# A change to a kernel

A Trainium2 kernel in raw Bass. Each change is traced through the code before it is run; then its result is given, and at the end why.

## The inputs

The reference program's inputs, by name, type and shape:

~~~text
L0_attn_a_x: float32 [8, 512, 128]
L0_attn_a_Wq: float32 [128, 128]
L0_attn_a_Wk: float32 [128, 128]
L0_attn_a_Wv: float32 [128, 128]
L0_attn_a_Wo: float32 [128, 128]
L0_attn_b_W_attn: float32 [384, 128]
L0_attn_b_W_out: float32 [128, 128]
L0_ffn_Ws: float32 [128, 8]
L0_ffn_bs: float32 [8]
L0_ffn_Wg: float32 [8, 128, 344]
L0_ffn_Wu: float32 [8, 128, 344]
L0_ffn_Wd: float32 [8, 344, 128]
L1_attn_a_Wk: float32 [128, 1024]
L1_attn_a_Wv: float32 [128, 1024]
L1_attn_a_Wq: float32 [128, 1024]
L1_attn_a_Wbeta: float32 [128, 16]
L1_attn_a_Wout: float32 [1024, 128]
L1_attn_b_Wq: float32 [128, 128]
L1_attn_b_Wk: float32 [128, 128]
L1_attn_b_Wv: float32 [128, 128]
L1_attn_b_Wp: float32 [128, 128]
L1_attn_b_bp: float32 [128]
L1_attn_b_rel_embed: float32 [256, 128]
L1_ffn_gate_w: float32 [8, 128]
L1_ffn_down_w: float32 [8, 64, 128]
L1_ffn_down_b: float32 [8, 64]
L1_ffn_up_w: float32 [8, 128, 64]
L1_ffn_up_b: float32 [8, 128]
~~~

## The kernel

This version passes the check below. Parts that the changes do not touch are left out, as marked.

~~~python
from contextlib import ExitStack
import concourse.bass as bass
from concourse import mybir
F32 = mybir.dt.float32
BF16 = mybir.dt.bfloat16
ACT = mybir.ActivationFunctionType
ALU = mybir.AluOpType
AX = mybir.AxisListType
P = 128
T = 512
NT = T // P
H = 16
# ... lines 13 to 53 left out
LAYERS = ["attn_a", "moe_1", "attn_b", "moe_2", "lin_attn", "adapter_1", "rel_attn", "adapter_2"]
CALLS = 2 * len(LAYERS)
def build(nc, a_x, a_wq, a_wk, a_wv, a_wo, b_wattn, b_wout, m_ws, m_bs, m_wg, m_wu, m_wd,
# ... lines 57 to 65 left out
    with ExitStack() as ctx:
# ... lines 67 to 79 left out
        before = sb("before", [P, E, E])
# ... lines 81 to 106 left out
        xs = [sb(f"x_{n}", [P, NT, P]) for n in "ab"]
# ... lines 108 to 210 left out
        x_in = [sem(f"x_{n}_loaded") for n in "ab"]
        x_out = sem("x_stored")
        step = sem("vector_step")
        x_done = sem("layer_done")
        normed = sem("norm_stats")
        rstd_ok = sem("norm_rstd")
        xn_ok = sem("norm_rows")
        xn_T = sem("norm_transposed")
        xnT_ok = sem("norm_columns")
# ... lines 220 to 317 left out
        ended = sem("turn_ended")
        turn_sems = range(step.num, ended.num + 1)
        x_rows = a_x.rearrange("b (t p) d -> b p t d", p=P)
# ... lines 321 to 345 left out
            (wout_l[:, :, :], l_wout.rearrange("(c p) d -> p c d", p=P)),
        ]
        @block.sync
        def _(sp):
            with nc.allow_non_contiguous_dma(reason="biases by partition"):
                for dst, src in loads:
                    sp.dma_start(dst, src).then_inc(loaded, 16)
            for m in range(2):
                sp.dma_start(xs[m][:, :, :], x_rows[m]).then_inc(x_in[m], 16)
            for dst, src in expert_loads:
# ... lines 356 to 367 stand in the diff
                sp.sem_clear(turn_sems)
                sp.nop().then_inc(started, 1)
                sp.wait_ge(x_out, 32 * b + 32)
                if not last:
                    sp.dma_start(xs[1][:, :, :], x_rows[2 * b + 3]).then_inc(x_in[1], 16)
            with sp.Fori(0, B // 2 - 1) as b:
                turn(b, False)
            turn(B // 2 - 1, True)
        def attn_call(n):
            return n + 2 * (n // 2)
        def moe_call(n):
            return n + 2 + 2 * (n // 2)
        def lin_call(n):
            return n + 8
        def adapter_call(n):
            return n + 10 + 2 * (n // 2)
        def rel_call(n):
            return n + 12
        def column_head(c):
            return (c + 2) % G4
        def pad_bank(i):
            return (3, 7, 4, 5)[i % 4]
        def row_bank(entry):
            what, i = entry
            if (what, i) == ("max", GROUPS - 1) or what == "heads" and i >= GROUPS - 2:
                return 6
            if (what, i) == ("heads", GROUPS - 3):
                return 0
# ... lines 396 to 403 stand in the diff
            pool_norm(eng, attn_call(2 * p + 1))
            for c in range(JOBS):
                g, hh, j = c // ROWS4, column_head(c), c % ROWS4 // G4
                eng.wait_ge(s_exp, JOBS * p + c + 1)
                v = prob4[:, g % 2, hh, C_COL[j]:C_COL[j] + P]
                if j == 2:
                    v = bass.AP(v.tensor, v.offset, [list(v.ap[0]), [C_COL[3] - C_COL[2], 2], [1, P]])
                eng.affine_select(out=v, in_=v, compare_op=ALU.is_ge, fill=0.0, base=0,
                                  pattern=[[0, 2], [1, P]] if j == 2 else [[1, P]],
                                  channel_multiplier=-1).then_inc(s_keep, 1)
                if c == WIDE + 1:
                    pool_norm(eng, moe_call(2 * p))
# ... lines 416 to 421 left out
        def pool_rel(eng, n):
# ... lines 423 to 432 left out
            for c in range(P // IC):
# ... lines 434 to 436 left out
                for b in (0, 4, 7, 8):
                    v = sc[:, :, b, IC * c:IC * c + IC]
                    eng.affine_select(out=v, in_=v, compare_op=ALU.is_gt, fill=0.0, base=IC * c,
                                      pattern=[[0, H], [1, IC]],
                                      channel_multiplier=-1).then_inc(r_diag, 1)
        def pool_lin(eng, n):
            eng.wait_ge(x_done, 2 * lin_call(n))
# ... lines 444 to 464 left out
        def _(eng):
# ... lines 466 to 468 left out
            for o in (keep_ge, head_of, pair_of, before):
                eng.memset(o if o is ones_row else o[...], 1.0).then_inc(zeroed, 1)
# ... lines 471 to 476 left out
            for m in (ident, identb):
                eng.affine_select(out=m[:, :], in_=m[:, :], compare_op=ALU.not_equal, fill=1.0, base=0,
                                  pattern=[[-1, P]], channel_multiplier=1).then_inc(const, 1)
            eng.affine_select(out=mask_kq[:, :], in_=mask_kq[:, :], compare_op=ALU.is_ge, fill=MASKED, base=0,
                              pattern=[[1, P]], channel_multiplier=-1).then_inc(const, 1)
            eng.affine_select(out=keep_ge[:, :], in_=keep_ge[:, :], compare_op=ALU.is_ge, fill=0.0, base=0,
                              pattern=[[-1, P]], channel_multiplier=1).then_inc(const, 1)
            eng.affine_select(out=before[:, :, :], in_=before[:, :, :], compare_op=ALU.is_gt, fill=0.0, base=0,
                              pattern=[[1, E], [-1, E]], channel_multiplier=0).then_inc(const, 1)
            n_const = 5
            for spread, of_slot in ((spread_q, Q_PART), (spread_k, K_PART)):
                for slot, x_part in enumerate(of_slot):
                    v = spread[:, x_part, :, :, slot, :]
                    eng.affine_select(out=v, in_=v, compare_op=ALU.not_equal, fill=1.0, base=0,
# ... lines 491 to 494 left out
            eng.affine_select(out=v, in_=v, compare_op=ALU.is_ge, fill=MASKED, base=0,
                              pattern=[[-1, P]], channel_multiplier=1).then_inc(const, 1)
            n_const += 1
            for hh in range(G4):
                eng.wait_ge(const, n_const)
                eng.affine_select(out=k_one[:, :], in_=k_one[:, :], compare_op=ALU.not_equal, fill=1.0,
                                  base=-(32 * hh + HD), pattern=[[0, 1]],
                                  channel_multiplier=1).then_inc(const, 1)
                n_const += 1
            for tab, n, width in ((head_of, H, HD), (pair_of, 2, DM)):
                eng.affine_select(out=tab[:, :], in_=tab[:, :], compare_op=ALU.is_ge, fill=0.0, base=0,
                                  pattern=[[-width, n]], channel_multiplier=1).then_inc(const, 1)
                n_const += 1
                eng.wait_ge(const, n_const)
                eng.affine_select(out=tab[:, :], in_=tab[:, :], compare_op=ALU.is_gt, fill=0.0, base=width,
# ... lines 510 to 518 stand in the diff
                pool_attn(eng, 1)
                for n in range(2, 4):
                    pool_norm(eng, moe_call(n) + 1)
                for n in range(2):
                    pool_norm(eng, lin_call(n) + 1)
                    pool_lin(eng, n)
                for n in range(2):
                    pool_norm(eng, adapter_call(n) + 1)
# ... lines 527 to 535 stand in the diff
            if w == 0:
                eng.wait_ge(a_qst, H // 2 * n + at + 1)
            elif at < 2:
                eng.wait_ge(a_kst, 2 * n + at + 1)
            else:
                eng.wait_ge(a_ksa, (H // 2 - 2) * n + at - 1)
# ... lines 542 to 548 stand in the diff
            eng.activation(qk_part(0, 0), bank(0), ACT.Copy, scale=scale).then_inc(a_hi, 1)
            eng.wait_ge(a_proj, 3 * n + 2)
            eng.activation(qk_part(1, 0), bank(1), ACT.Copy).then_inc(a_hi, 1)
            for w in range(2):
                eng.wait_ge(a_res, 2 * n + w + 1)
                eng.activation(qk_part(w, 1), res[:, w, :], ACT.Copy).then_inc(a_mid, 1)
        def act_stack(eng, n, w, at):
            i = spread_job(w, at)
            eng.wait_ge(a_spread, H * n + i + 1)
            eng.activation((q_st, k_st)[w][:, at, :], bank(spread_bank(i)),
                           ACT.Copy).then_inc((a_qst, a_ksa)[w], 1)
# ... lines 560 to 564 left out
        def act_attn(eng, p, scale):
# ... lines 566 to 578 left out
            for c in range(JOBS):
# ... lines 580 to 587 left out
                for what, i in BEHIND.get(c + LEAD, []):
                    if what == "norm":
                        act_norm(eng, attn_call(2 * p + 1), row_bank((what, i)))
# ... lines 591 to 594 left out
                if c == HOOK + 2:
                    act_norm(eng, moe_call(2 * p), 0)
# ... lines 597 to 599 left out
        def act_moe(eng, n):
            eng.wait_ge(m_lgd, n + 1)
            eng.activation(ex[:, :, :], lgd[:, :, :], ACT.Exp).then_inc(m_ex, 1)
            for i in range(E * NF):
# ... lines 604 to 608 left out
                if i == 6 * NF - 1:
                    act_norm(eng, moe_call(n) + 1, 7)
        def act_lin(eng, n):
# ... lines 612 to 618 left out
            for i in range(2 * NC2):
# ... lines 620 to 627 left out
                if i == NC2 + 3:
                    act_norm(eng, lin_call(n) + 1, 7)
# ... lines 630 to 649 left out
                i.then_inc(l_sts, 1)
                if c >= 2:
                    columns(c - 2)
            columns(NC2 - 2)
            columns(NC2 - 1)
        def act_adapter(eng, n):
            eng.wait_ge(d_lgs, n + 1)
            eng.activation(d_ex[:, :], d_lg[:, :], ACT.Exp, bias=d_negm[:, 0:1],
                           accum_out=d_z[:, 0:1]).then_inc(d_exs, 1)
            for k in range(KD):
                eng.wait_ge(d_dn, KD * n + k + 1)
# ... lines 661 to 668 stand in the diff
            act_stack(eng, n, 0, 1)
            for i in range(P // 8):
                q8 = slice(8 * i, 8 * i + 8)
                eng.wait_ge(r_rel_ok, 2 * (P // 8) * n + 2 * i + 2)
                v = bank((2 * i + 1) % 4).rearrange("p (i t h) -> p h t i", i=8, t=NT)
                eng.activation(sc[:, :, 1:10:4, q8], v[:, :, 1:4, :], ACT.Copy)
                eng.activation(sc[:, :, 3, q8], v[:, :, 3, :], ACT.Copy).then_inc(r_odd, 1)
                eng.wait_ge(r_even, P // 8 * n + i + 1)
                v = bank((2 * i) % 4).rearrange("p (i t h) -> p h t i", i=8, t=NT)
                eng.activation(sc[:, :, 2:7:4, q8], v[:, :, 2:4, :], ACT.Copy).then_inc(r_late, 1)
                if i % 4 == 2 and i // 2 + 1 < H // 2:
# ... lines 680 to 695 left out
            for i in range(1, PAIRS + 2):
# ... lines 697 to 699 left out
                if i == PAIRS + 1:
                    act_norm(eng, rel_call(n) + 1, 0)
                if i <= PAIRS:
                    exps(2 * i - 2)
                if i >= 2:
                    columns(2 * i - 3)
                if i >= 4 and i % 2 == 0:
                    group_columns(eng, n, NG * (4 + n) + i // 2 - 2, 7, a_pv, NG * n + i // 2 - 1)
            group_columns(eng, n, NG * (5 + n) - 1, 7, a_pv, NG * (n + 1))
            eng.wait_ge(a_oT, 4 + n + 1)
            eng.activation(xnTs[n % 2][:, :], bank(0), ACT.Copy).then_inc(a_oTs, 1)
# ... lines 711 to 718 stand in the diff
                act_attn(eng, 1, float(P) ** -0.5)
                for n in range(2, 4):
                    act_moe(eng, n)
                for n in range(2):
                    act_lin(eng, n)
                for n in range(2):
                    act_adapter(eng, n)
                for n in range(2):
                    act_rel(eng, n)
# ... lines 728 to 746 stand in the diff
                m = eng.matmul(bank(2)[:, P * t:P * t + P], xnT[:, P * t:P * t + P], w[:, 2, :],
                               start=True, stop=True)
            m.then_inc(a_proj, 1)
        def pe_spread(eng, n, step):
            w2 = step % 2
            places = [2 * (step // 2), 2 * (step // 2) + 1]
            if step >= 2:
                wait_stacked(eng, n, w2, places[1] - 2)
            for x_part in range(3):
                if step < 2:
# ... lines 757 to 759 left out
                    m = eng.matmul(bank(spread_bank(spread_job(w2, at))), spread,
                                   qk_part(w2, x_part), start=(x_part == 0), stop=(x_part == 2))
                    if x_part == 2:
                        m.then_inc(a_spread, 1)
        def group_rows(eng, who, at, bk):
            xnT = xnTs[who]
            eng.wait_ge(a_cols, at + 1)
            for t in range(NT):
                m = eng.transpose(bank(bk)[:, P * t:P * t + P], xnT[:, P * t:P * t + P], ident[:, :])
            m.then_inc(a_rows, 1)
# ... lines 770 to 776 stand in the diff
            fill(eng, 3, 2)
            out = [bank(4 + t // 2)[:, P * (t % 2):P * (t % 2) + P] for t in range(NT)]
            if bias is not None:
                for t in range(NT):
                    eng.matmul(out[t], ones_row, bias, start=(t % 2 == 0), stop=False, skip_group_check=True)
            eng.wait_ge(a_oTs, n + 1)
            for t in range(NT):
                m = eng.matmul(out[t], xnT[:, P * t:P * t + P], w_out, start=bias is None, stop=True,
                               skip_group_check=True)
                if t % 2 == 1:
# ... lines 787 to 792 left out
        def pe_attn(eng, p, w):
            def wait_place(entry):
                if PLACE[entry] < 4:
                    return
                what, i = PLACES[PLACE[entry] - 4]
                if what == "max":
                    eng.wait_ge(s_shift, GROUPS * p + i + 1)
                elif what == "heads":
                    eng.wait_ge(a_o, GROUPS * p + i + 1)
                elif what == "row":
                    eng.wait_ge(s_max, JOBS * p + i + 1)
# ... lines 804 to 810 stand in the diff
                    eng.wait_ge(a_oTs, 2 * p + 1)
                elif what == "out":
                    eng.wait_ge(x_done, 2 * attn_call(2 * p) + 2)
            def project(i):
                if i >= 2 * NG:
                    bk = row_bank(("project", i))
                    wait_place(("project", i))
                else:
                    bk = pad_bank(i)
                    if i >= 4:
                        eng.wait_ge(p_st, 2 * GROUPS * p + i - 3)
                    elif i >= 2 and attn_call(2 * p) > 0:
                        eng.wait_ge(x_done, 2 * attn_call(2 * p))
# ... lines 824 to 886 left out
            def weigh_group(g, keys):
                last = min(keys[-1], 2)
                eng.wait_ge(s_keep, JOBS * p + ROWS4 * g + G4 * (last + 1))
# ... lines 890 to 913 left out
                wait_place(("out", 0))
                eng.wait_ge(a_oTs, 2 * p + 1)
                for t in range(NT):
                    m = eng.matmul(bank(bk)[:, P * t:P * t + P], xnTs[0][:, P * t:P * t + P], w[:, 1, :],
                                   start=True, stop=True)
                    if t % 2 == 1:
                        m.then_inc(a_y, 1)
            def behind(what, i):
                if what == "norm":
                    wait_place((what, i))
# ... lines 924 to 930 stand in the diff
                    project_values(1, row_bank((what, i)))
                elif what == "out_columns":
# ... lines 933 to 939 stand in the diff
                    for k in range(3 * (i // 2), 3 * (i // 2) + 3):
                        score_rows(k)
            eng.wait_ge(p_st, 2 * GROUPS * p + 6)
            project_values(0, 7)
            for k in range(3 * NG, JOBS + LEAD):
                if k < JOBS:
                    score_rows(k)
                idle = (k + 2) % G4
                if 2 * NG + 2 <= k < LEAD - 2 and idle != 1:
                    eng.wait_ge(p_st, 2 * GROUPS * p + 5 + idle)
                    fill_strip(idle, pad_bank(idle))
                g, at = (k - LEAD) // ROWS4, (k - LEAD) % ROWS4
                if k >= LEAD:
                    score_columns(k - LEAD)
                    if k - LEAD == HOOK:
                        pe_norm(eng, moe_call(2 * p), 0)
# ... lines 956 to 959 left out
                        max_columns(k // ROWS4 - 1)
                    if g >= 1:
                        head_rows(g - 1)
                for what, i in BEHIND.get(k, []):
                    behind(what, i)
                if k >= LEAD and at == 10:
                    weigh_group(g, [0, 1])
            weigh_group(GROUPS - 1, [2, 3])
            head_rows(GROUPS - 1)
            pe_out(eng, 2 * p + 1, attn_call(2 * p + 1), w[:, 1, :], None)
# ... lines 970 to 976 stand in the diff
            def down(e):
                eng.wait_ge(m_h, NF * (E * n + e + 1))
                if e >= 2:
                    eng.wait_ge(m_acc, E * n + e - 1)
                for t in range(NT):
                    for j, (_, w) in enumerate(FT):
                        m = eng.matmul(bank(4 + e % 2)[:, P * t:P * t + P],
                                       hidden[0:w, e % 2, j, P * t:P * t + P], wd[0:w, e, j, :],
                                       start=(j == 0), stop=(j == NF - 1))
                m.then_inc(m_y, 1)
            for e in range(E):
# ... lines 988 to 992 left out
                               start=True, stop=True).then_inc(m_g, 1)
                    if i >= 2:
                        eng.wait_ge(m_h, E * NF * n + i - 1)
                    eng.matmul(bank(2 + i % 2)[0:w, :], wu[:, e, f0:f0 + w], xnT[:, :],
                               start=True, stop=True).then_inc(m_u, 1)
                if e == 5:
                    pe_norm(eng, moe_call(n) + 1, 7)
                if e >= 1:
                    down(e - 1)
            down(E - 1)
# ... lines 1003 to 1009 stand in the diff
            m.then_inc(l_bz, 1)
            def sum_squares(i):
                eng.wait_ge(l_sqr, NC2 * n + i + 1)
                if i == 0:
                    eng.wait_ge(l_be, n + 1)
                for t in range(NT):
                    at = NT * H + H * t + 2 * i
                    m = eng.matmul(bank(6)[:, at:at + 2], l_sq[:, i % 2, P * t:P * t + P], pair_of[:, :],
                                   start=True, stop=True)
                m.then_inc(l_ss, 1)
# ... lines 1020 to 1028 left out
            for i in range(2 * NC2):
# ... lines 1030 to 1033 left out
                if i == NC2:
                    eng.wait_ge(x_done, 2 * lin_call(n))
                if i == NC2 + 2:
                    pe_norm(eng, lin_call(n) + 1, 7)
                if i >= NC2 and i % 2 == 1:
                    key_rows((i - NC2) // 2)
                if i % 2 == 1 and i >= 3:
                    sum_squares(i // 2 - 1)
            for i in range(NC2):
                if i < NT:
                    key_rows(NT + i)
                if i == 0:
                    sum_squares(NC2 - 1)
                if i >= 2:
                    eng.wait_ge(l_vr, NC2 * n + i - 1)
# ... lines 1049 to 1055 stand in the diff
                    eng.wait_ge(l_wts, 2 * NC2 * n + 2 * c)
                else:
                    eng.wait_ge(l_qk, 2 * NC2 * n + 2 * NC2)
                for t in range(NT):
                    for r in range(2):
                        m = eng.matmul(bank(r)[:, P * t:P * t + P], l_kT[64 * r:64 * r + 64, c, P * t:P * t + P],
                                       l_qT[64 * r:64 * r + 64, c, P * t:P * t + P], start=True, stop=True)
                        if t == NT - 1:
                            m.then_inc(l_sc, 1)
            def states(c):
                eng.wait_ge(l_vks, NC2 * n + c + 1)
# ... lines 1067 to 1083 left out
                    o = bank(4 + c % 2)[:, P * t:P * t + P]
                    for r in range(2):
                        m = eng.matmul(o[:, DM * r:DM * r + DM], l_wt[:, c % 2, r, t, :],
                                       l_vk[:, t, P * c + DM * r:P * c + DM * r + DM],
                                       start=(r == 0), stop=(t == NT - 1 and r == 1), skip_group_check=True)
                    if t < NT - 1:
                        m = eng.matmul(o, l_qT[:, c, P * t:P * t + P], l_st[:, c % 2, t, :],
                                       start=False, stop=True, skip_group_check=True)
                m.then_inc(l_o, 1)
            def transposes(c):
                eng.wait_ge(l_os, NC2 * n + c + 1)
# ... lines 1095 to 1101 stand in the diff
            for c in range(NC2 + 3):
                if c < NC2:
                    scores(c)
                    states(c)
                if c >= NC2:
                    fill(eng, 2, (6, 3, 3)[c - NC2])
                if 1 <= c <= NC2:
                    outputs(c - 1)
                if c >= 3:
                    transposes(c - 3)
            eng.wait_ge(l_oTs, NC2 * n + NC2)
            for t in range(NT):
                for c in range(NC2):
                    m = eng.matmul(bank(2 + t // 2)[:, P * (t % 2):P * (t % 2) + P], l_kT[:, c, P * t:P * t + P],
                                   wout_l[:, c, :], start=(c == 0), stop=(c == NC2 - 1))
                if t % 2 == 1:
# ... lines 1118 to 1124 stand in the diff
                eng.matmul(bank(k), downT[:, k, :], xnT[:, :], start=True, stop=True).then_inc(d_dn, 1)
                if k == 0:
                    eng.wait_ge(d_pool, n + 1)
                    eng.matmul(bank(6)[:, 0:E], pool_rep[:, :], gateT[:, :], start=True,
                               stop=True).then_inc(d_gate_ok, 1)
            fill(eng, 5, 12)
            eng.wait_ge(d_ws, n + 1)
            eng.transpose(bank(6)[0:E, 0:P], d_w[:, :], ident[:, :]).then_inc(d_wTp, 1)
            fill(eng, 4, 6)
            eng.wait_ge(d_hs, KD * (n + 1))
            if adapter_call(n) + 1 < CALLS:
                pe_norm(eng, adapter_call(n) + 1, 0)
            eng.wait_ge(d_ups, n + 1)
            for t in range(NT):
                o = bank(4 + t // 2)[:, P * (t % 2):P * (t % 2) + P]
                for k in range(KD):
                    m = eng.matmul(o, d_hid[:, k, P * t:P * t + P], d_up[:, k, :], start=(k == 0), stop=(k == KD - 1))
                if t % 2 == 1:
                    m.then_inc(d_y, 1)
# ... lines 1144 to 1149 stand in the diff
            eng.wait_ge(a_res, 2 * n + 2)
            eng.wait_ge(a_v, 4 + n + 1)
            pe_spread(eng, n, 0)
            pe_spread(eng, n, 1)
            for i in range(P // 8):
                for par in range(2):
                    k = 2 * i + par
                    if i >= 2:
                        eng.wait_ge((r_even, r_odd)[par], i - 1)
                    if i >= 2 and par == 0:
                        eng.wait_ge(r_late, P // 8 * n + i - 1)
# ... lines 1161 to 1173 left out
            def qk(p, j):
# ... lines 1175 to 1177 left out
                else:
                    wait_stacked(eng, n, 0, H // 2 - 1)
                    wait_stacked(eng, n, 1, H // 2 - 1)
                    fill(eng, 7, 4)
# ... lines 1182 to 1228 left out
            for i in range(PAIRS + 2):
# ... lines 1230 to 1235 left out
                if i < 2:
                    fill(eng, 7, (10, 4)[i])
                if i < PAIRS:
                    qk(i, 1)
                if i < 2:
                    fill(eng, 7, (6, 4)[i])
                if i >= 2:
                    columns(2 * i - 4)
                if i == PAIRS + 1:
                    pe_norm(eng, rel_call(n) + 1, 0)
# ... lines 1246 to 1253 left out
            weigh(NG - 1)
            group_rows(eng, n, NG * (5 + n) - 1, 7)
            pe_out(eng, 4 + n, rel_call(n), w[:, 3, :], bp_row)
        @block.tensor
        def _(eng):
            eng.wait_ge(loaded, 16 * len(loads))
            eng.wait_ge(const, CONSTS)
            for n in range(NSTAGE):
                m = eng.transpose(bank(n // 4)[:, P * (n % 4):P * (n % 4) + P], stage[:, n, :], ident[:, :])
                if n % 4 == 3 or n == NSTAGE - 1:
# ... lines 1264 to 1273 stand in the diff
                pe_attn(eng, 1, w_b)
                for n in range(2, 4):
                    pe_moe(eng, n)
                for n in range(2):
                    pe_lin(eng, n)
                for n in range(2):
                    pe_adapter(eng, n)
                for n in range(2):
                    pe_rel(eng, n, w_r)
                for n in range(2, 4):
# ... lines 1284 to 1290 stand in the diff
            def link(ins):
                steps[0] += 1
                ins.then_inc(step, 1)
                eng.wait_ge(step, steps[0])
# ... lines 1295 to 1309 stand in the diff
                        m = eng.bn_aggr(moments[:, t, :], stats[:, t, :])
                    else:
# ... lines 1312 to 1318 stand in the diff
            def add_to_x(bk, done, n):
                x = xs[n % 2]
                for i in range(2):
                    eng.wait_ge(done, 2 * n + i + 1)
                    tiles = slice(2 * i, 2 * i + 2)
                    eng.tensor_tensor(x[:, tiles, :], x[:, tiles, :],
                                      bank(bk + i)[:, 0:2 * P].rearrange("p (t d) -> p t d", t=2),
                                      ALU.add).then_inc(x_done, 1)
            def copy_values(bk):
                eng.tensor_copy(values[:, :, :, 0:HD], bank(bk).rearrange("p (t h d) -> p t h d", t=NT, h=H))\
# ... lines 1329 to 1356 left out
            def attn(p, loaded_x=None):
# ... lines 1358 to 1382 left out
                for k in range(JOBS + 3):
# ... lines 1384 to 1388 left out
                    if k == 15:
                        norm_stats(attn_call(2 * p + 1), loaded_x)
                    if k == 19:
                        norm_rows(attn_call(2 * p + 1))
# ... lines 1393 to 1396 left out
                    for entry in BEHIND.get(k, []):
# ... lines 1398 to 1400 left out
                        if entry[0] == "out":
                            eng.wait_ge(a_y, 2 * (2 * p + 1))
                            eng.tensor_tensor(xs[0][:, :, :], xs[0][:, :, :],
                                              bank(row_bank(entry)).rearrange("p (t d) -> p t d", t=NT),
                                              ALU.add).then_inc(x_done, 2)
                norm_stats(moe_call(2 * p))
                norm_rows(moe_call(2 * p))
# ... lines 1408 to 1410 left out
            def moe(n):
                x = xs[n % 2]
# ... lines 1413 to 1433 left out
                def add(e):
# ... lines 1435 to 1444 left out
                    if e == E - 1:
                        eng.wait_ge(m_acc, E * (n + 1))
                        eng.nop().then_inc(x_done, 2)
                for e in range(E):
                    for j, (_, w) in enumerate(FT):
# ... lines 1450 to 1456 left out
                        if (e, j) == (4, 0):
                            norm_rows(moe_call(n) + 1)
                    if e >= 1:
                        add(e - 1)
                    if e == 3:
                        norm_stats(moe_call(n) + 1)
                add(E - 1)
            def lin(n):
# ... lines 1465 to 1467 left out
                norm_stats(lin_call(n) + 1)
                norm_rows(lin_call(n) + 1)
# ... lines 1470 to 1529 left out
                inverse_norms(1)
                scale_values(0)
                scale_values(1)
                for c in range(NC2):
                    mask_scores(c)
                    if c + 2 < NC2:
                        scale_values(c + 2)
                    sum_states(c)
                    if c == 0:
                        inverse_norms(0)
                    if c >= 1:
# ... lines 1541 to 1549 stand in the diff
                if adapter_call(n) + 1 < CALLS:
                    norm_stats(adapter_call(n) + 1)
                eng.wait_ge(d_gate_ok, n + 1)
                link(eng.tensor_copy(d_lg[:, :], bank(6)[:, 0:E]))
                eng.tensor_reduce(d_negm[:, 0:1], d_lg[:, :], AX.X, ALU.max, negate=True).then_inc(d_lgs, 1)
                if adapter_call(n) + 1 < CALLS:
                    norm_rows(adapter_call(n) + 1)
                mine = d_lg[:, :].unsqueeze(2).to_broadcast([P, E, E])
                other = d_lg[:, :].unsqueeze(1).to_broadcast([P, E, E])
                link(eng.tensor_tensor(d_eq[:, :, :], other, mine, ALU.is_equal))
                link(eng.tensor_tensor(d_eq[:, :, :], d_eq[:, :, :], before[:, :, :], ALU.mult))
                link(eng.tensor_tensor(d_gt[:, :, :], other, mine, ALU.is_gt))
                link(eng.tensor_tensor(d_gt[:, :, :], d_gt[:, :, :], d_eq[:, :, :], ALU.add))
                link(eng.tensor_reduce(d_rank[:, :], d_gt[:, :, :], AX.X, ALU.add))
                eng.wait_ge(d_exs, n + 1)
                link(eng.scalar_tensor_tensor(out=d_w[:, :], in0=d_rank[:, :], scalar=2.0, in1=d_ex[:, :],
                                              op0=ALU.is_lt, op1=ALU.mult))
                link(eng.tensor_reduce(d_s[:, 0:1], d_w[:, :], AX.X, ALU.add))
                link(eng.scalar_tensor_tensor(out=d_s[:, 0:1], in0=d_z[:, 0:1], scalar=1e-8, in1=d_s[:, 0:1],
                                              op0=ALU.mult, op1=ALU.add))
                link(eng.reciprocal(d_s[:, 0:1], d_s[:, 0:1]))
                eng.tensor_scalar(d_w[:, :], d_w[:, :], d_s[:, 0:1], None, ALU.mult).then_inc(d_ws, 1)
                eng.wait_ge(d_ws, n + 1)
                link(eng.tensor_scalar(d_w4[:, :], d_w[:, 0:E:2], pair_of[:, 0:1], None, ALU.mult))
                link(eng.scalar_tensor_tensor(out=d_w4[:, :], in0=d_w[:, 1:E:2], scalar=pair_of[:, 1:2],
                                              in1=d_w4[:, :], op0=ALU.mult, op1=ALU.add))
# ... lines 1576 to 1581 stand in the diff
                eng.wait_ge(d_based, n + 1)
                add_to_x(4, d_y, n)
            def rel(n):
                parts_of_qk(n, float(HD) ** -0.5)
                def mask(c):
                    if c == 0:
                        eng.wait_ge(r_shift, n + 1)
                        eng.wait_ge(a_lo, 2 * n + 2)
                    if c >= 2:
                        eng.wait_ge(r_rel_ok, 2 * (P // 8) * n + 2 * (IC // 8) * (c - 1))
                    mask_q(eng, c, 0).then_inc(r_qm, 1)
# ... lines 1593 to 1632 left out
                for i in range(PAIRS + 2):
# ... lines 1634 to 1647 left out
                    if i == PAIRS:
                        norm_stats(rel_call(n) + 1)
                        norm_rows(rel_call(n) + 1)
# ... lines 1651 to 1668 left out
                              ALU.subtract).then_inc(set_up, 1)
            eng.wait_ge(set_up, 2)
            eng.tensor_copy(relT[:, 1, 0:2 * P], rel_res[:, :])
            eng.tensor_copy(relT[:, 1, 2 * P:3 * P], rel_res[:, 0:P])
            eng.tensor_copy(downT[:, 0:2, :], b4[2][:, 2:4, :]).then_inc(weights, 1)
            eng.tensor_copy(downT[:, 2:4, :], b4[3][:, 0:2, :])
            eng.tensor_copy(upT[:, 0:2, :], b4[3][:, 2:4, :]).then_inc(weights, 1)
            eng.tensor_copy(upT[:, 2:4, :], b4[4][:, 0:2, :]).then_inc(weights, 1)
            eng.wait_ge(stage_T, (NSTAGE + 3) // 4 + 1)
            eng.tensor_copy(gateT[:, :], bank(6)[:, 0:E]).then_inc(set_up, 1)
            eng.wait_ge(set_up, 3)
# ... lines 1680 to 1689 stand in the diff
                attn(1)
                for n in range(2, 4):
                    moe(n)
                for n in range(2):
                    lin(n)
                for n in range(2):
# ... lines 1696 to 1705 stand in the diff
        'L1_attn_b_Wv', 'L1_attn_b_Wp', 'L1_attn_b_bp', 'L1_attn_b_rel_embed', 'L1_ffn_gate_w',
        'L1_ffn_down_w', 'L1_ffn_down_b', 'L1_ffn_up_w', 'L1_ffn_up_b']
def kernel(**inputs):
    import numpy as _np
    import concourse.bacc as _bacc
    from concourse import mybir as _mybir
    from concourse.bass_utils import run_bass_kernel_spmd as _run
    nc = _bacc.Bacc("TRN2", target_bir_lowering=False, num_devices=1)
    arrays, args = {}, []
    for name in _INS:
        a = _np.ascontiguousarray(inputs[name])
# ... lines 1717 to 1723 left out
~~~

## The check

Each version is built for the chip and then run in the instruction-level simulator with its race detector on. The run must end, and the outputs must be finite and agree with the reference within bounds. A version can fail by a data race, a semaphore race, a deadlock, NaN or inf, wrong values, a read of memory that it has not written, or a refusal by the build. The simulator fills memory that was never written with NaN and refuses most reads of bytes that still belong to an earlier tile.

## Change 1, to the kernel above

~~~diff
--- before.py
+++ after.py
@@ -356,12 +356,14 @@
                 sp.dma_start(dst, src).then_inc(experts_in, 16)
             for dst, src in lin_loads:
                 sp.dma_start(dst, src).then_inc(lin_in, 16)
+            sp.wait_ge(ended, 4)
+            sp.sem_clear(turn_sems)
+            sp.nop().then_inc(started, 1)
             def turn(b, last):
                 sp.wait_ge(x_done, 2 * CALLS - 2)
                 sp.dma_start(out_rows[2 * b], xs[0][:, :, :]).then_inc(x_out, 16)
-                if not last:
-                    sp.wait_ge(x_out, 32 * b + 16)
-                    sp.dma_start(xs[0][:, :, :], x_rows[2 * b + 2]).then_inc(x_in[0], 16)
+                sp.wait_ge(x_out, 32 * b + 16)
+                sp.dma_start(xs[0][:, :, :], x_rows[0 if last else 2 * b + 2]).then_inc(x_in[0], 16)
                 sp.wait_ge(x_done, 2 * CALLS)
                 sp.dma_start(out_rows[2 * b + 1], xs[1][:, :, :]).then_inc(x_out, 16)
                 sp.wait_ge(ended, 4)
@@ -396,8 +398,10 @@
             return (0, 1, 2, 6)[PLACE[entry] % 4]
         def column_bank(c):
             return 3 + c % 3 if c < WIDE else 1 + (c - WIDE) % 5
+        def norm_number(j):
+            return max(j - 1, 0)
         def pool_norm(eng, j):
-            eng.wait_ge(normed, 12 * j + 12)
+            eng.wait_ge(normed, 12 * norm_number(j) + 12)
             eng.tensor_tensor(rstd[:, :], rstd[:, :], half[:, 0:1].to_broadcast([P, NT]),
                               ALU.pow).then_inc(rstd_ok, 1)
         def pool_attn(eng, p):
@@ -510,9 +514,11 @@
                                   pattern=[[width, n]], channel_multiplier=-1).then_inc(const, 1)
                 n_const += 1
             assert n_const == CONSTS
+            pool_norm(eng, 0)
+            eng.nop().then_inc(ended, 1)
+            eng.wait_ge(started, 1)
             with eng.Fori(0, B // 2) as b:
                 eng.memset(max_tile[:, :, :, :], 0.0).then_inc(s_zero, 1)
-                pool_norm(eng, 0)
                 pool_attn(eng, 0)
                 for n in range(2):
                     pool_norm(eng, moe_call(n) + 1)
@@ -527,9 +533,10 @@
                 for n in range(2):
                     pool_rel(eng, n)
                     pool_norm(eng, rel_call(n) + 1)
-                pool_norm(eng, adapter_call(2) + 1)
+                for n in range(2, 4):
+                    pool_norm(eng, adapter_call(n) + 1)
                 eng.nop().then_inc(ended, 1)
-                eng.wait_ge(started, b + 1)
+                eng.wait_ge(started, b + 2)
         def spread_job(w, at):
             return 4 * (at // 2) + 2 * w + at % 2
         def wait_stacked(eng, n, w, at):
@@ -542,7 +549,7 @@
         def spread_bank(i):
             return 4 + i % 4
         def act_norm(eng, j, bk):
-            eng.wait_ge(xn_T, j + 1)
+            eng.wait_ge(xn_T, norm_number(j) + 1)
             eng.activation(xnTs[j % 2][:, :], bank(bk), ACT.Copy).then_inc(xnT_ok, 1)
         def act_parts(eng, n, scale):
             eng.wait_ge(a_proj, 3 * n + 1)
@@ -661,8 +668,7 @@
                 eng.activation(d_hid[:, k, :], bank(k), ACT.Gelu, bias=down_b[:, k:k + 1]).then_inc(d_hs, 1)
             eng.wait_ge(d_wTp, n + 1)
             eng.activation(d_wT[0:E, :], bank(6)[0:E, 0:P], ACT.Copy).then_inc(d_wTs, 1)
-            if adapter_call(n) + 1 < CALLS:
-                act_norm(eng, adapter_call(n) + 1, 0)
+            act_norm(eng, adapter_call(n) + 1, 0)
         def act_rel(eng, n):
             act_parts(eng, n, float(HD) ** -0.5)
             act_stack(eng, n, 0, 0)
@@ -711,8 +717,10 @@
         @block.scalar
         def _(eng):
             eng.wait_ge(weights, 6)
+            act_norm(eng, 0, 6)
+            eng.nop().then_inc(ended, 1)
+            eng.wait_ge(started, 1)
             with eng.Fori(0, B // 2) as b:
-                act_norm(eng, 0, 6)
                 act_attn(eng, 0, float(HD) ** -0.5)
                 for n in range(2):
                     act_moe(eng, n)
@@ -728,19 +736,19 @@
                 for n in range(2, 4):
                     act_adapter(eng, n)
                 eng.nop().then_inc(ended, 1)
-                eng.wait_ge(started, b + 1)
+                eng.wait_ge(started, b + 2)
         def fill(eng, bk, count):
             moving = relT[:, :, :].rearrange("p a b -> p (a b)")[:, 0:T]
             for _ in range(count):
                 eng.matmul(bank(bk), identb[:, :], moving, start=True, stop=True)
         def pe_norm(eng, j, bk):
             for t in range(NT):
-                eng.wait_ge(xn_ok, 4 * j + t + 1)
+                eng.wait_ge(xn_ok, 4 * norm_number(j) + t + 1)
                 m = eng.transpose(bank(bk)[:, P * t:P * t + P], xns[j % 2][:, t, :], ident[:, :])
             m.then_inc(xn_T, 1)
         def pe_project(eng, n, w):
             xnT = xnTs[n % 2]
-            eng.wait_ge(xnT_ok, rel_call(n) + 1)
+            eng.wait_ge(xnT_ok, rel_call(n))
             eng.matmul(bank(0), w[:, 0, :], xnT[:, :], start=True, stop=True).then_inc(a_proj, 1)
             eng.matmul(bank(1), w[:, 1, :], xnT[:, :], start=True, stop=True).then_inc(a_proj, 1)
             for t in range(NT):
@@ -770,7 +778,7 @@
         def pe_out(eng, n, call, w_out, bias):
             xn, xnT = xns[n % 2], xnTs[n % 2]
             eng.wait_ge(a_o, NG * (n + 1))
-            eng.wait_ge(xnT_ok, call + 2)
+            eng.wait_ge(xnT_ok, call + 1)
             for t in range(NT):
                 m = eng.transpose(bank(0)[:, P * t:P * t + P], xn[:, t, :], ident[:, :])
             m.then_inc(a_oT, 1)
@@ -804,7 +812,7 @@
                 elif what == "project":
                     eng.wait_ge(p_st, 2 * GROUPS * p + i + 1)
                 elif what == "norm":
-                    eng.wait_ge(xnT_ok, attn_call(2 * p + 1) + 1)
+                    eng.wait_ge(xnT_ok, attn_call(2 * p + 1))
                 elif what == "values":
                     eng.wait_ge(a_v, 2 * p + 2)
                 elif what == "out_columns":
@@ -924,7 +932,7 @@
                     pe_norm(eng, attn_call(2 * p + 1), row_bank((what, i)))
                 elif what == "project":
                     if i == 2 * NG:
-                        eng.wait_ge(xnT_ok, attn_call(2 * p + 1) + 1)
+                        eng.wait_ge(xnT_ok, attn_call(2 * p + 1))
                     project(i)
                 elif what == "values":
                     wait_place((what, i))
@@ -933,7 +941,8 @@
                     out_columns()
                 else:
                     out_rows_of_a()
-            eng.wait_ge(xnT_ok, attn_call(2 * p) + 1)
+            if p > 0:
+                eng.wait_ge(xnT_ok, attn_call(2 * p))
             for i in range(2 * NG):
                 project(i)
                 if i % 2 == 1:
@@ -970,7 +979,7 @@
         def pe_moe(eng, n):
             eng.wait_ge(experts_in, 16 * len(expert_loads))
             xnT = xnTs[n % 2]
-            eng.wait_ge(xnT_ok, moe_call(n) + 1)
+            eng.wait_ge(xnT_ok, moe_call(n))
             for t in range(NT):
                 m = eng.matmul(bank(6)[:, E * t:E * t + E], xnT[:, P * t:P * t + P], ws[:, :], start=True, stop=True)
             m.then_inc(m_logit, 1)
@@ -1003,7 +1012,7 @@
         def pe_lin(eng, n):
             xnT = xnTs[n % 2]
             eng.wait_ge(lin_in, 16 * len(lin_loads))
-            eng.wait_ge(xnT_ok, lin_call(n) + 1)
+            eng.wait_ge(xnT_ok, lin_call(n))
             for t in range(NT):
                 m = eng.matmul(bank(6)[:, H * t:H * t + H], xnT[:, P * t:P * t + P], wbeta[:, :],
                                start=True, stop=True)
@@ -1049,7 +1058,7 @@
                 eng.matmul(bank(4 + i % 2), xnT[:, P * (i % NT):P * (i % NT) + P],
                            wv_l[:, 512 * (i // NT):512 * (i // NT) + 512],
                            start=True, stop=True).then_inc(l_vp, 1)
-            eng.wait_ge(xnT_ok, lin_call(n) + 2)
+            eng.wait_ge(xnT_ok, lin_call(n) + 1)
             fill(eng, 7, 14)
             def scores(c):
                 if c >= 1:
@@ -1095,7 +1104,7 @@
                 if c >= 2:
                     eng.wait_ge(l_oTs, NC2 * n + c - 1)
                 elif c == 1:
-                    eng.wait_ge(xnT_ok, lin_call(n) + 2)
+                    eng.wait_ge(xnT_ok, lin_call(n) + 1)
                 for t in range(NT):
                     m = eng.transpose(bank(6 + c % 2)[:, P * t:P * t + P], l_v[:, t, P * c:P * c + P], ident[:, :])
                 m.then_inc(l_oT, 1)
@@ -1118,7 +1127,7 @@
                     m.then_inc(l_y, 1)
         def pe_adapter(eng, n):
             xnT = xnTs[n % 2]
-            eng.wait_ge(xnT_ok, adapter_call(n) + 1)
+            eng.wait_ge(xnT_ok, adapter_call(n))
             for k in range(KD):
                 if k == 2:
                     eng.wait_ge(x_done, 2 * adapter_call(n))
@@ -1144,6 +1153,9 @@
                 if t == 0:
                     eng.wait_ge(d_wTs, n + 1)
                     eng.matmul(bank(7)[:, 0:P], d_wT[0:E, :], up_b[:, :], start=True, stop=True).then_inc(d_bias, 1)
+            if adapter_call(n) + 1 == CALLS:
+                fill(eng, 6, 6)
+                pe_norm(eng, CALLS, 0)
         def pe_rel(eng, n, w):
             pe_project(eng, n, w)
             fill(eng, 3, 9)
@@ -1264,10 +1276,10 @@
                     m.then_inc(stage_T, 1)
             eng.transpose(bank(6)[:, 0:E], stage_gate[0:E, :], ident[0:E, 0:E]).then_inc(stage_T, 1)
             eng.wait_ge(weights, 6)
+            pe_norm(eng, 0, 6)
+            eng.nop().then_inc(ended, 1)
+            eng.wait_ge(started, 1)
             with eng.Fori(0, B // 2) as b:
-                fill(eng, 3, 4)
-                pe_norm(eng, 0, 6)
-                fill(eng, 3, 3)
                 pe_attn(eng, 0, w_a)
                 for n in range(2):
                     pe_moe(eng, n)
@@ -1284,7 +1296,7 @@
                     pe_adapter(eng, n)
                 eng.nop().then_inc(ended, 1)
                 fill(eng, 3, 18)
-                eng.wait_ge(started, b + 1)
+                eng.wait_ge(started, b + 2)
         @block.vector
         def _(eng):
             steps = [0]
@@ -1295,15 +1307,15 @@
             def flat(n):
                 return bank(n).rearrange("p (t d) -> p t d", t=NT)
             def norm_stats(j, loaded_x=None):
-                if j < 2:
-                    eng.wait_ge(x_in[j], loaded_x)
+                if loaded_x is not None:
+                    eng.wait_ge(x_in[j % 2], loaded_x)
                 else:
                     eng.wait_ge(x_done, 2 * (j - 1))
                 for seen, what, t in ((0, "stats", 0), (0, "stats", 1), (0, "stats", 2), (0, "stats", 3),
                                       (1, "mean", 0), (2, "mean", 1), (3, "mean", 2), (4, "mean", 3),
                                       (5, "var", 0), (6, "var", 1), (7, "var", 2), (8, "var", 3)):
                     if seen:
-                        eng.wait_ge(normed, 12 * j + seen)
+                        eng.wait_ge(normed, 12 * norm_number(j) + seen)
                     if what == "stats":
                         m = eng.bn_stats(stats[:, t, :], xs[j % 2][:, t, :])
                     elif what == "mean":
@@ -1312,7 +1324,7 @@
                         m = eng.tensor_scalar(rstd[:, t:t + 1], moments[:, t, 1:2], EPS, None, ALU.add)
                     m.then_inc(normed, 1)
             def norm_rows(j):
-                eng.wait_ge(rstd_ok, j + 1)
+                eng.wait_ge(rstd_ok, norm_number(j) + 1)
                 for t in range(NT):
                     eng.tensor_scalar(xns[j % 2][:, t, :], xs[j % 2][:, t, :], moments[:, t, 0:1], rstd[:, t:t + 1],
                                       ALU.subtract, ALU.mult).then_inc(xn_ok, 1)
@@ -1541,9 +1553,9 @@
                         scale_out(c - 1)
                 scale_out(NC2 - 1)
                 add_to_x(2, l_y, n)
-            def adapter(n):
+            def adapter(n, loaded_x=None):
                 x, xnT = xs[n % 2], xnTs[n % 2]
-                eng.wait_ge(xnT_ok, adapter_call(n) + 1)
+                eng.wait_ge(xnT_ok, adapter_call(n))
                 link(eng.tensor_reduce(pooled[:, 0:1], xnT[:, :], AX.X, ALU.add))
                 eng.tensor_scalar(pool_rep[:, :], pooled[:, 0:1].to_broadcast([P, P]), 1.0 / T, None,
                                   ALU.mult).then_inc(d_pool, 1)
@@ -1576,6 +1588,9 @@
                 for k in range(KD):
                     i = eng.tensor_scalar(d_up[:, k, :], upT[:, k, :], d_w4[:, k:k + 1], None, ALU.mult)
                 i.then_inc(d_ups, 1)
+                if adapter_call(n) + 1 == CALLS:
+                    norm_stats(CALLS, loaded_x)
+                    norm_rows(CALLS)
                 eng.wait_ge(d_bias, n + 1)
                 eng.tensor_tensor(x[:, :, :], x[:, :, :], bank(7)[:, 0:P].unsqueeze(1).to_broadcast([P, NT, P]),
                                   ALU.add).then_inc(d_based, 1)
@@ -1680,10 +1695,12 @@
             eng.memset(bank(6), 0.0)
             eng.memset(bank(7), 0.0).then_inc(weights, 1)
             eng.wait_ge(const, CONSTS)
+            norm_stats(0, 16)
+            norm_rows(0)
+            eng.nop().then_inc(ended, 1)
+            eng.wait_ge(started, 1)
             with eng.Fori(0, B // 2) as b:
                 steps[0] = 0
-                norm_stats(0, 16 * b + 16)
-                norm_rows(0)
                 attn(0, 16 * b + 16)
                 for n in range(2):
                     moe(n)
@@ -1696,10 +1713,10 @@
                     adapter(n)
                 for n in range(2):
                     rel(n)
-                for n in range(2, 4):
-                    adapter(n)
+                adapter(2)
+                adapter(3, 16 * b + 32)
                 eng.nop().then_inc(ended, 1)
-                eng.wait_ge(started, b + 1)
+                eng.wait_ge(started, b + 2)
 _INS = ['L0_attn_a_x', 'L0_attn_a_Wq', 'L0_attn_a_Wk', 'L0_attn_a_Wv', 'L0_attn_a_Wo', 'L0_attn_b_W_attn',
         'L0_attn_b_W_out', 'L0_ffn_Ws', 'L0_ffn_bs', 'L0_ffn_Wg', 'L0_ffn_Wu', 'L0_ffn_Wd', 'L1_attn_a_Wk',
         'L1_attn_a_Wv', 'L1_attn_a_Wq', 'L1_attn_a_Wbeta', 'L1_attn_a_Wout', 'L1_attn_b_Wq', 'L1_attn_b_Wk',
~~~

### Trace

1. Hunks in order.
- SP: adds a prologue of `wait_ge(ended, 4)`, `sem_clear(turn_sems)` and `started` +1. The reload of `xs[0]` now happens on the last turn too, from `x_rows[0]`.
- `norm_number(j) = max(j - 1, 0)` enters `pool_norm`, `act_norm`, `pe_norm`, `norm_stats` and `norm_rows` (semaphores `normed`, `rstd_ok`, `xn_ok`, `xn_T`).
- Pool, ACT, PE and DVE: norm 0 moves ahead of the loop, followed by a nop on `ended` and a wait `started >= 1`. Loop ends wait for `b + 2`.
- Pool, ACT, PE and DVE: norm 16 (`CALLS`) is added at the end of each turn, on `xs[0]`, `xns[0]`, `xnTs[0]` and bank 0.
- PE and DVE waits on `xnT_ok` drop by one. The first wait of `pe_attn` applies only for `p > 0`.
- PE: `fill(eng, 3, 4)` and `fill(eng, 3, 3)` leave, and `fill(eng, 6, 6)` enters before `pe_norm(eng, CALLS, 0)`.
- DVE: `norm_stats` chooses its input wait by `loaded_x`, and `adapter(3, 16 * b + 32)` supplies one.

2. Norm counts. The prologue does norm 0 and the clear zeroes its counts. A turn then does norms 1 to 16, numbered 0 to 15. Norm 1 waits `normed` 12, norm 2 waits 24, norm 16 waits 12 * 15 + 12 = 192. Consumers: the layer with call n reads norm n, which is increment n of `xnT_ok`; for example `rel_call(0)` = 12 waits 12. `pe_out` wants norm call+1, hence `call + 1`. The numbers agree in every printed line.

3. Input counts. `x_in`, `x_out` are declared before `step`, so they lie outside `range(step.num, ended.num + 1)` provided numbers follow declaration. `x_in[0]` is 16 after the preload and 16 * b + 32 after the reload in turn b, which is what `adapter(3, 16 * b + 32)` waits for. Norm 1 takes `x_in[1]` at 16 * b + 16. `attn(1)` passes None, so calls 4 and 5 wait on `x_done`. On the last turn the load of `x_rows[0]` is in range and the same DVE wait is met. No mismatch.

4. Can the reload deadlock? SP waits `x_done >= 30`, which adapter 2 (call 14) gives. It stores `xs[0]`, waits `x_out >= 32 * b + 16` and loads. DVE waits for that load inside adapter 3, before adding to `xs[1]`. SP's wait for `x_done >= 32` comes after the load is issued. No cycle. The store completes before the load overwrites `xs[0]`, by the `x_out` wait.

5. Buffers of norm 16. `xns[0]` was last transposed for norm 14, and adapter 2's wait on `xnT_ok` 14 covers it. `moments` and `rstd` were last read by `norm_rows(15)`; adapter 3's DVE wait on `xnT_ok` 15 covers that through PE and ACT. `xnTs[0]` was read by adapter 2's matmuls, which precede `pe_norm(CALLS)` on PE; the Trainium skill on TensorE says matmuls complete in program order, so ACT's wait on `xn_T` orders the overwrite. Bank 0 held `d_dn` for k = 0, read by Gelu; `wait_ge(d_hs, KD * (n + 1))` closes it. Bank 6 held `d_wTp`; PE waited `d_wTs` before the bias matmul, ahead of `fill(eng, 6, 6)`.

6. Which increments are known complete when SP clears? Before the change SP first waited `x_done` 32. Norm 15's `xnT_ok` was waited by `pe_adapter`, and the adapter chain ends in `x_done`, so that increment preceded the clear. The nops on `ended` did not need to carry completion of it.

7. Same question in the prologue.
- DVE: `norm_rows(0)` increments `xn_ok`, and PE waits for all 4 before its transposes.
- Pool: `rstd_ok` is waited by DVE.
- PE: `xn_T` is waited by ACT.
- ACT: `eng.activation(xnTs[j % 2][:, :], bank(bk), ACT.Copy).then_inc(xnT_ok, 1)`, next `eng.nop().then_inc(ended, 1)`.

Nobody waits for that `xnT_ok`: its only former reader for p = 0 is now under `if p > 0`. Does the nop imply that the activation has finished? The Trainium skill on PSUM says a nop is a sequencer instruction that waits for earlier instructions to be dispatched, not completed, and that its increment is not a completion signal. The kernel respects this elsewhere: in `moe`, `wait_ge(m_acc, E * (n + 1))` stands directly before `eng.nop().then_inc(x_done, 2)`.

So `ended` can reach 4 while the 512-column activation is in flight. `sp.sem_clear(turn_sems)` then covers `xnT_ok` (declared between `step` and `ended`) with no order against its pending +1. If the +1 lands after the clear, `xnT_ok` is one ahead for the turn, and `wait_ge(xnT_ok, 1)` inside `pe_out` or before the second attention can be met by norm 0's increment instead of norm 1's.

8. The same at each turn's end. ACT's last work in adapter 3 is `act_norm(eng, 16, 0)` and then the nop. `x_done` 32 comes from DVE adding banks 4 to 5, fed by PE's `d_y`, which needs nothing from norm 16's activation. SP's two waits, `x_done >= 32` and `ended >= 4`, leave the sixteenth `xnT_ok` increment unordered with the clear again.

9. A consequence for data: `project(0)` on PE in turn 0 reads `xnTs[0]` with no wait but `started >= 1`, which rests on the same nop. The read of `xnTs[0]` is thus unordered with the activation's write. This comes after the clear, since `started` is incremented after it.

10. Remaining places. The first projections of the next turn write banks 3, 7, 4 and 5: banks 7 and 4 to 5 were read by DVE before `x_done` 32, so SP's wait covers them. Bank 3 is only filled by PE. `started` counts 1 after the prologue and b + 2 after turn b, matching the waits. The `max_tile` memset stays in the loop.

11. Weighing. Counts, banks and the reload hold. The fault is the unawaited `xnT_ok` increment of norm 0 (and norm 16) against `sem_clear`, met first in the prologue; the unordered read of `xnTs[0]` by PE follows it. Both rest on the nop not being a completion signal; a checker that orders the nop after ACT's earlier work would let the version pass. The forecast is a semaphore race at the prologue's clear, with the data race on `xnTs[0]` second.

Verdict before the run: it fails with a semaphore race (chance of passing: 23 in 100).

### Result

The version failed with a semaphore race.

~~~text
SemaphoreRace: SP (I-84) clears semaphore 118:norm_columns from 1 to 0 but is not ordered after these increments of it, which may then land after it:
  Activation (I-904) (incremented it to 1)
~~~

## Trying a fix

Steps 7 and 8 found it: Activation I-904 is norm 0's `xnT_ok` increment, SP I-84 the prologue's clear of semaphore 118. ACT must wait for its own count before each `ended` nop: 1 in the prologue, `CALLS` per turn.

~~~diff
--- before.py
+++ after.py
@@ -719,4 +719,5 @@
             eng.wait_ge(weights, 6)
             act_norm(eng, 0, 6)
+            eng.wait_ge(xnT_ok, 1)
             eng.nop().then_inc(ended, 1)
             eng.wait_ge(started, 1)
@@ -736,4 +737,5 @@
                 for n in range(2, 4):
                     act_adapter(eng, n)
+                eng.wait_ge(xnT_ok, CALLS)
                 eng.nop().then_inc(ended, 1)
                 eng.wait_ge(started, b + 2)
~~~

Each wait puts the last `xnT_ok` increment before `ended`, hence before the clear and before PE's next read of `xnTs[0]`. Norms 1 to 16 give 16 increments, so `CALLS` is met; ACT alone makes them, and norm 16 needs nothing that follows `ended`, so no deadlock arises. The remaining risk is a second race in left-out lines that the first error hid, such as a bank formerly protected by norm 0. Chance of passing: 87 in 100.

The patched version passed the check.

The run confirms that two waits on ACT clear the reported race and that no second fault shows in the check; the patched version was not run on a chip. It does not test either wait alone, so the need for the `CALLS` wait rests on the code. The patch cures the fault by adding real order before both clears. It keeps the whole change and gives up only the overlap of ACT's `ended` nop with its last activation.

## Why change 1 failed

By the Trainium skill on PSUM, a nop waits only until earlier instructions are dispatched, so its increment does not signal completion.

In the kernel before the change, PE's `wait_ge(xnT_ok, attn_call(2 * p) + 1)` consumed norm 0's increment, and `pe_adapter` and `adapter` waited for the last one, all ahead of `x_done` 32.

A chip could be harmed: a late +1 leaves the count one ahead, so PE could overwrite the bank of norm 1 before ACT has copied it to `xnTs[1]` (not run).

The trace in hindsight. Step 7 decided it, with the activation, the prologue's clear and the nop that left them unordered.

Three details are false. Step 3 says that `attn(1)` passes None, "so calls 4 and 5 wait on `x_done`"; that covers norm 5 only, for norm 4's statistics come from `moe(1)`, whose `norm_stats(moe_call(n) + 1)` gives no `loaded_x`, so they wait on `x_done` too. Step 7 puts "`wait_ge(xnT_ok, 1)` inside `pe_out`"; with `attn_call(1)` = 1 the first such wait there is `call + 1` = 2, and the waits for 1 are in `wait_place` and before `project`. Step 10 says "Bank 3 is only filled by PE"; the adapter's `bank(k)` products, one of them in bank 3, are read by Gelu. `wait_ge(d_hs, KD * (n + 1))` closes that.

Step 11's doubt whether the checker orders a nop after earlier ACT work is settled: it does not. Step 9's unordered read of `xnTs[0]` is absent from the patched version, whose wait precedes `ended` and so `started`. Step 3 rested on declaration order for semaphore numbers.

To carry over. When work moves ahead of a semaphore clear and the wait on its last increment is dropped, check that the clear is still ordered after that increment, for instance by a wait for it on the clearer or on an engine that then signals the clearer; a nop queued behind the work does not show that it finished.
